# A change to a kernel

A Trainium2 kernel in raw Bass. Each change is traced through the code before it is run; then its result is given, and at the end why.

## The inputs

From the reference program:

~~~python
kernel_name = 'mk_gnn_preln_d1_gnn_r16_673c24'
~~~

The reference program's inputs, by name, type and shape:

~~~text
x: float32 [1024, 512]
src: int32 [16384]
dst: int32 [16384]
L0_gnn_cond: float32 [16, 256, 512]
L0_gnn_bn_w: float32 [512]
L0_gnn_bn_b: float32 [512]
L0_gnn_gcn_in_w: float32 [512, 512]
L0_gnn_gcn_in_b: float32 [512]
L0_gnn_gcn_out_w: float32 [512, 512]
L0_gnn_gcn_out_b: float32 [512]
L0_gnn_Wq: float32 [4, 512, 512]
L0_gnn_Wk: float32 [4, 512, 512]
L0_gnn_Wv: float32 [4, 512, 512]
L0_gnn_Wo: float32 [4, 512, 512]
L0_gnn_ln2_w: float32 [4, 512]
L0_gnn_ln2_b: float32 [4, 512]
L0_gnn_ln3_w: float32 [4, 512]
L0_gnn_ln3_b: float32 [4, 512]
L0_gnn_geglu_w: float32 [4, 512, 4096]
L0_gnn_geglu_b: float32 [4, 4096]
L0_gnn_ffo_w: float32 [4, 2048, 512]
L0_gnn_ffo_b: float32 [4, 512]
~~~

## The kernel

This version passes the check below. Parts that the changes do not touch are left out, as marked.

~~~python
import concourse.bass as bass
from concourse import mybir
from contextlib import ExitStack
def gnn_preln_kernel(
    nc: bass.Bass,
    x: bass.AP,
    src: bass.AP,
    dst: bass.AP,
    condT: bass.AP,
    pieces: bass.AP,
    cols: bass.AP,
    rows: bass.AP,
    out: bass.AP,
):
    f32 = mybir.dt.float32
    f32r = mybir.dt.float32r
    f16 = mybir.dt.float16
# ... lines 18 to 22 left out
    P = 128
    N, D = x.shape
    NT, KC = N // P, D // P
# ... lines 26 to 28 left out
    E = src.shape[0] * src.shape[1]
    CHUNKS = E // P
    HALF = N // 2
# ... lines 32 to 35 left out
    FIRST_PIECES = 10
    COL = {"bn_w": 0, "bn_b": 4, "ln2_w": 8, "ln2_b": 24, "ln3_w": 40, "ln3_b": 56, "geglu_b": 72}
    EPS = 1e-5
    FLUSHES = 3
# ... lines 40 to 45 stand in the diff
    ROUND = 1.5 * 2.0 ** 23
# ... lines 47 to 52 stand in the diff
        def sb(name, shape, dt, where=ctx):
            return where.enter_context(nc.sbuf_tensor(name, shape, dt))
        def sem(name):
            return ctx.enter_context(nc.semaphore(name))
        stage = sb("stage", [P, 2, 1024], f32)
        oT_hi = sb("oT_hi", [P, PAIRS, P], f32r)
        oT_lo = sb("oT_lo", [P, PAIRS, P], f32r)
        o_full = sb("o_full", [P, PAIRS, P], f32)
        full = sb("full", [P, 2, D], f32)
# ... lines 62 to 69 left out
        nmx = sb("nmx", [P, 2], f32)
        rsum = sb("rsum", [P, 2], f32)
        rinv = sb("rinv", [P, 2], f32)
        deg = sb("deg", [P, NT], f32)
        dinv = sb("dinv", [P, NT], f32)
        bn = sb("bn", [P, 8], f32)
        x_stats = sb("x_stats", [P, NT, 6], f32)
        x_mv = sb("x_mv", [P, NT, 2], f32)
        x_veps = sb("x_veps", [P, NT], f32)
# ... lines 79 to 84 stand in the diff
        def overlay(*uses):
            made = []
            for use in uses:
                with ExitStack() as where:
                    made.append([sb(*one, where) for one in use])
            big = max(sum(size(one) for one in use) for use in uses)
            ctx.enter_context(nc.sbuf_tensor(f"room_of_{uses[0][0][0]}", [P, big], mybir.dt.int8))
            return made
        def size(one):
            n = 2 if one[2] in (f16, i16) else 4
            for d in one[1][1:]:
                n *= d
            return n
        (h,), (oh_s, oh_d, iota0, iota1, shift, minus, before, ones16, ind, ge, per_col, need_row), (_, raw0) = overlay(
            [("h", [P, NT, D], f32)],
            [("oh_s", [P, RING, P], f16), ("oh_d", [P, RING, HALF], f16), ("iota0", [P, SLOTS + 1], f16),
             ("iota1", [P, HALF], f16), ("shift", [P, HALF], f16), ("minus", [P, P], f16),
# ... lines 102 to 109 stand in the diff
            [("over_wq_lo", [P, KC, D], f32), ("dig_l", [P, NT, HALF], f32), ("xs_b", [P, NT // 2, D], f32)])
        (at_hi,), cond, xT3 = overlay(
            [("at_hi", [P, NT, N], f32r)],
            [(f"cond{s}_{part}", [P, KC, 2 * M], f32r) for s in range(2) for part in ("hi", "lo")],
            [(f"xT3{s}_{part}", [P, KC, HALF], f32r) for s in range(2) for part in ("hi", "lo")])
        cond_hi, cond_lo, xT3_hi, xT3_lo = cond[0::2], cond[1::2], xT3[0::2], xT3[1::2]
        (at_lo,), (counts,), (z1, x1), (v_hi, v_lo), (wg_hi, wg_lo) = overlay(
            [("at_lo", [P, NT, N], f32r)],
# ... lines 118 to 121 left out
        (x0T,), (oh_s2, oh_d2), (at16,), (xs_2,), (kT_hi, kT_lo, pT), (wf_hi, wf_lo) = overlay(
            [("x0T", [P, KC, N], f32)],
            [("oh_s2", [P, RING, P], f16), ("oh_d2", [P, RING, HALF], f16)],
            [("at16", [P, NT, N], i16)],
            [("xs_2", [P, NT, D], f32)],
            [("kT_hi", [P, 2 * M], f32r), ("kT_lo", [P, 2 * M], f32r),
             ("pT", [P, 4, 2, P], f32r)],
            [("wf_hi", [P, 2, 2, D], f32r), ("wf_lo", [P, 2, 2, D], f32r)])
        (d_low, d_high), (xs_hi,), (at16b,), (pe_, pn, q_sb, z2, xT2_hi, xT2_lo), (f0_hi, f0_lo) = overlay(
            [("d_low", [P, CHUNKS, 32], f16), ("d_high", [P, 32, CHUNKS], f16)],
            [("xs_hi", [P, NT, D], f32r)],
            [("at16b", [P, NT, N], i16)],
            [("p_exp", [P, 2, M], f32), ("p_norm", [P, 2, M], f32), ("q_sb", [P, D], f32),
             ("z2", [P, D], f32), ("xT2_hi", [P, KC, P], f32r), ("xT2_lo", [P, KC, P], f32r)],
            [("f0_hi", [P, 2, N], f32r), ("f0_lo", [P, 2, N], f32r)])
        (xs_lo,), (z3,), (f1_hi, f1_lo) = overlay(
# ... lines 138 to 147 stand in the diff
        yT_lo = w_lo[:, 1:3].rearrange("p a c n -> p (a c n)").rearrange("p (k n) -> p k n", n=N)
        f_hi, f_lo = [f0_hi, f1_hi], [f0_lo, f1_lo]
        pos_in = dig_h[:, 0:2, :].rearrange("p a (c n) -> p (a c) n", n=P)
        strip = ind[:, :, :].rearrange("p b n -> p (b n)")[:, 0:HALF + 3 * P]
        one_of = [ind[:, 3, :], ind[:, 7, :]]
        upto = dig_l[:, 0, :].bitcast(f16).rearrange("p (b n) -> p b n", n=P)
        d5_i = dig_l[:, 1, 0:2 * CHUNKS].bitcast(i32).rearrange("p (a n) -> p a n", a=2)
        blk_i = dig_l[:, 2, 0:CHUNKS].bitcast(i32)
# ... lines 156 to 175 left out
        def low_of(t):
            return dig_l[:, t, 0:HALF // 2].bitcast(i16)
        def low_sum(t):
            return counts[:, t, 0:HALF // 2].bitcast(i16)
        def digit(words):
            return words.bitcast(i16).rearrange("p (n two) -> p n two", two=2)[:, :, 0]
        def xs_of(use, t):
            return xs_2[:, t, :] if use else (xs_a, xs_b)[t // (NT // 2)][:, t % (NT // 2), :]
# ... lines 184 to 189 stand in the diff
        cols_in, ends_in, row_in = sem("cols_in"), sem("ends_in"), sem("row_in")
        stage_in = [sem("stage_in0"), sem("stage_in1")]
        raw_in = sem("raw_in")
        res_in = [sem("res_in0"), sem("res_in1")]
        at_out, at_in, out_done = sem("at_out"), sem("at_in"), sem("out_done")
        waited = sem("waited")
        const_ok, iota_ok, before_ok = sem("const_ok"), sem("iota_ok"), sem("before_ok")
        ends_ok, ind_ok, d5_ok, pay_ok = sem("ends_ok"), sem("ind_ok"), sem("d5_ok"), sem("pay_ok")
        col_mm, col_ok, upto_ok, n_mm, need_ok = (sem("col_mm"), sem("col_ok"), sem("upto_ok"), sem("n_mm"),
# ... lines 199 to 207 stand in the diff
        x0_ok, x0_far, res_ok, x0_mm, x0T_ok = sem("x0_ok"), sem("x0_far"), sem("res_ok"), sem("x0_mm"), sem("x0T_ok")
        bn_ok, bnf_ok, y_far, y_hi, y_lo = sem("bn_ok"), sem("y_far"), sem("bnf_ok"), sem("y_hi"), sem("y_lo")
        c_hi, c_lo = sem("c_hi"), sem("c_lo")
        oh_ok, sign_ok, oh_used, a_hi, a_lo = sem("oh_ok"), sem("sign_ok"), sem("oh_used"), sem("a_hi"), sem("a_lo")
        a_digit, a_low, a_dec = sem("a_digit"), sem("a_low"), sem("a_dec")
        xs_lo_odd, agg_half = sem("xs_lo_odd"), sem("agg_half")
        deg_mm, deg_ok, dinv_ok = sem("deg_mm"), sem("deg_ok"), sem("dinv_ok")
        g_mm, xs_ok, xs_hi_ok, xs_lo_ok, agg_mm, gcn_ok = (
            sem("g_mm"), sem("xs_ok"), sem("xs_hi_ok"), sem("xs_lo_ok"), sem("agg_mm"), sem("gcn_ok"))
        hT_mm = sem("hT_mm")
        w_hi_ok, w_ok = sem("w_hi_ok"), sem("w_ok")
# ... lines 219 to 254 left out
        def _(sp):
            sp.dma_start(ends_i[:, 0, :], src).then_inc(ends_in, 16)
            sp.dma_start(ends_i[:, 1, :], dst).then_inc(ends_in, 16)
            for half in range(2):
                r = slice(half * NT // 2, (half + 1) * NT // 2)
                sp.dma_start(x1[:, r, :], x.rearrange("(t p) d -> p t d", p=P)[:, r, :]).then_inc(x_in[half], 16)
            sp.dma_start(cols_sb[:, :], cols).then_inc(cols_in, 16)
            sp.dma_start(bias_row[:, :], rows[0:1, :].partition_broadcast(P)).then_inc(row_in, 16)
# ... lines 263 to 278 left out
            sp.dma_start(at_s, at16[:, :, :].rearrange("p t n -> p (t n)")).then_inc(at_out, 16)
            for n in range(8, FIRST_PIECES):
                piece(n, n % 2)
            sp.wait_ge(w_ok, FIRST_PIECES)
# ... lines 283 to 288 left out
            sp.dma_start(bias_row[:, :], rows[1:2, :].partition_broadcast(P)).then_inc(row_in, 16)
            with sp.Fori(0, L) as l:
# ... lines 291 to 294 left out
                with sp.Fori(0, MG // 2) as j:
                    for a in range(2):
                        for r in range(4):
                            n = FIRST_PIECES + PIECES * l + 8 * j + 4 * a + r
                            sp.wait_ge(w_ok, n - 1)
                            sp.dma_start(stage[:, r % 2, :], pieces[n]).then_inc(stage_in[r % 2], 16)
                sp.wait_ge(h_bias, GROUPS * l + GROUPS)
                sp.dma_start(bias_row[:, :], rows[bass.ds(2 + l, 1), :].partition_broadcast(P)).then_inc(row_in, 16)
                sp.wait_ge(w_ok, FIRST_PIECES + PIECES * l + PIECES)
# ... lines 304 to 308 left out
            sp.wait_ge(w_ok, FIRST_PIECES + PIECES * L)
            for half, buf in enumerate((xs_a, xs_b)):
                r = slice(half * NT // 2, (half + 1) * NT // 2)
                sp.dma_start(buf[:, :, :], x.rearrange("(t p) d -> p t d", p=P)[:, r, :])\
                  .then_inc(res_in[half], 16)
# ... lines 314 to 320 left out
        def _(pool):
            pool.sem_inc(f_ok, 2)
            pool.sem_inc(x3_ok, 2)
            pool.memset(ident[:, :], 0.0).then_inc(const_ok, 1)
            pool.memset(mhalf[:, :], -0.5).then_inc(const_ok, 1)
            pool.wait_ge(const_ok, 2)
            pool.affine_select(out=ident[:, :], in_=ident[:, :], compare_op=ALU.not_equal, fill=1.0, base=0,
                               pattern=[[-1, P]], channel_multiplier=1).then_inc(const_ok, 1)
            pool.memset(ones16[:, :], 1.0).then_inc(const_ok, 1)
            pool.iota(iota0[:, :], pattern=[[1, SLOTS + 1]], base=0, channel_multiplier=0,
                      allow_small_or_imprecise_dtypes=True).then_inc(iota_ok, 1)
            pool.iota(index[:, :], pattern=[[1, 1]], base=1, channel_multiplier=1,
# ... lines 333 to 340 stand in the diff
                pool.wait_ge(rs, 2 * k + 1)
                pool.tensor_tensor(rstd[:, :], veps[:, :], mhalf[:, 0:1], ALU.pow).then_inc(rs, 1)
            def w_low(n, slot, hi, lo):
                pool.wait_ge(w_hi_ok, n + 1)
                pool.tensor_tensor(lo, stage[:, slot, :], bits(hi), ALU.subtract).then_inc(w_ok, 1)
            pool.wait_ge(d5_ok, 1)
            pool.wait_ge(iota_ok, 1)
            pool.tensor_tensor(d_low[:, :, :], d5[:, 0, :].unsqueeze(2).broadcast_to([P, CHUNKS, 32]),
                               iota0[:, 0:32].unsqueeze(1).broadcast_to([P, CHUNKS, 32]),
                               ALU.subtract).then_inc(d_low_ok, 1)
            for half in range(2):
                part = slice(half * NT // 2, (half + 1) * NT // 2)
                pool.wait_ge(x_ln, NT * half + NT)
                pool.tensor_scalar(x_veps[:, part], x_mv[:, part, 1], EPS, None, ALU.add).then_inc(x_rs, 1)
                pool.wait_ge(x_rs, 4 * half + 1)
                pool.tensor_tensor(x_rstd[:, part], x_veps[:, part], mhalf[:, part], ALU.pow).then_inc(x_rs, 1)
                pool.wait_ge(x_rs, 4 * half + 2)
                pool.tensor_tensor(x_nm[:, part], x_mv[:, part, 0], x_rstd[:, part], ALU.mult).then_inc(x_rs, 1)
                pool.wait_ge(x_rs, 4 * half + 3)
                pool.tensor_scalar(x_nm[:, part], x_nm[:, part], -1.0, None, ALU.mult).then_inc(x_rs, 1)
                if half == 0:
                    w_low(0, 0, attn_place(0, 0, 0), attn_place(1, 0, 0))
            pool.wait_ge(b_ln, 2 * KC)
            pool.tensor_scalar(x_veps[:, 0:KC], x_mv[:, 0:KC, 1], EPS, None, ALU.add).then_inc(b_rs, 1)
            pool.wait_ge(b_rs, 1)
            pool.tensor_tensor(x_veps[:, KC:2 * KC], x_veps[:, 0:KC], mhalf[:, 0:KC], ALU.pow).then_inc(b_rs, 1)
            pool.wait_ge(deg_ok, 1)
            pool.tensor_tensor(dinv[:, :], deg[:, :], mhalf[:, :], ALU.pow).then_inc(dinv_ok, 1)
            def zero_q():
                pool.memset(bits(qbd_hi[:, :, :, :]), 0.0).then_inc(qb_zero, 1)
                pool.memset(bits(qbd_lo[:, :, :, :]), 0.0).then_inc(qb_zero, 1)
            def xs_split(use, step):
                for t in range(0, NT, step):
# ... lines 374 to 382 stand in the diff
                    pool.wait_ge(x2_hi_ok, GROUPS * l + g + 1)
                    pool.tensor_tensor(xT2_lo[:, :, :].rearrange("p k n -> p (k n)"), full[:, 0, :],
                                       bits(xT2_hi[:, :, :].rearrange("p k n -> p (k n)")),
                                       ALU.subtract).then_inc(x2_ok, 1)
                rsqrt(norm0 + 1)
                x2_low(1)
                with pool.Fori(1, GROUPS - 1) as g:
                    rsqrt(norm0 + 2 * g)
# ... lines 391 to 400 left out
                def f_low(j, a, s):
                    half, c = s // 2, s % 2
                    pool.wait_ge(f_hi_ok, 32 * l + 8 * j + 4 * a + s + 1)
                    pool.tensor_tensor(f_lo[a][:, c, half * HALF:(half + 1) * HALF], ff[:, s % 2, :],
                                       bits(f_hi[a][:, c, half * HALF:(half + 1) * HALF]),
                                       ALU.subtract).then_inc(f_ok, 1)
# ... lines 407 to 435 left out
            for t in range(NT):
                pool.wait_ge(y_hi, KC + t + 1)
                pool.tensor_tensor(yT_lo[:, :, t * P:(t + 1) * P],
                                   full[:, t % 2, :].rearrange("p (k n) -> p k n", n=P),
                                   bits(yT_hi[:, :, t * P:(t + 1) * P]), ALU.subtract).then_inc(y_lo, 1)
            xs_split(1, 2)
        @block.scalar
        def _(act):
            def w_high(n, slot, place):
                wait_apart(act, stage_in[slot], 8 * n + (16 if slot == 0 else 8))
                act.activation(place, stage[:, slot, :], ACT.Copy).then_inc(w_hi_ok, 1)
            def cond_high(n, slot, part, raw):
                act.activation(cond_hi[slot][:, 2 * part:2 * part + 2, :].rearrange("p k n -> p (k n)"), raw[:, part, :],
                               ACT.Copy).then_inc(c_hi, 1)
            act.wait_ge(col_mm, 1)
            act.activation(per_col[:, :], ps[:, 0, 0:NT], ACT.Copy).then_inc(col_ok, 1)
            act.activation(deg[:, :], ps[:, 0, 0:NT], ACT.Copy).then_inc(col_ok, 1)
            act.wait_ge(col_ok, 2)
            act.wait_ge(before_ok, 1)
# ... lines 455 to 458 left out
            act.activation(need[0:NT, :], ps[0:NT, 1, 0:1], ACT.Copy, scale=1.0 / P, bias=(P - 1) / 2 / P)\
                .then_inc(need_ok, 1)
            act.wait_ge(need_ok, 1)
            act.activation(need[0:NT, :], need[0:NT, :], ACT.Copy, bias=ROUND).then_inc(need_ok, 1)
            act.wait_ge(need_ok, 2)
            act.activation(need_row[0:NT, :], need[0:NT, 0:1].broadcast_to([NT, P]), ACT.Copy, bias=-ROUND)\
# ... lines 465 to 474 stand in the diff
                               bias=x_nm[:, t:t + 1]).then_inc(x0_ok, 1)
            def x0T_of(t):
                act.wait_ge(x0_mm, t + 1)
# ... lines 478 to 480 left out
            def y_high(k):
                act.wait_ge(bn_ok, 3)
                act.activation(yT_hi[:, k, :], x0T[:, k, :], ACT.Identity, scale=bn[:, k:k + 1],
                               bias=bn[:, KC + k:KC + k + 1]).then_inc(y_hi, 1)
            def y_by_scalar(k):
                act.activation(y_place(k), x0T[:, k, :], ACT.Identity, scale=bn[:, k:k + 1],
                               bias=bn[:, KC + k:KC + k + 1]).then_inc(y_far, 1)
            def xs_high(use, t):
                act.wait_ge(xs_ok, NT * use + t + 1)
                act.activation(xs_hi[:, t, :], xs_of(use, t), ACT.Copy).then_inc(xs_hi_ok, 1)
# ... lines 491 to 495 left out
            def sign(c):
                if c >= RING:
                    act.wait_ge(oh_used, c - RING + 1)
                act.activation(oh_d[:, c % RING, 0:SLOTS + 1], iota0[:, :], ACT.Sign, scale=-1.0,
                               bias=chunk[:, c:c + 1])\
                    .then_inc(sign_ok, 1)
            def signs(first, end):
                for c in range(first, end):
# ... lines 504 to 507 left out
                z1_of(t)
            act.wait_ge(iota_ok, 1)
            act.wait_ge(pos_ok, 4)
# ... lines 511 to 519 stand in the diff
                    y_by_scalar(k)
                y_high(k)
            for t in range(NT):
                first = G_FIRST + 1 + G_STEP * t
                signs(first, min(first + G_STEP, CHUNKS))
# ... lines 525 to 527 left out
            def a_digits(f):
                place = [counts[:, t, HALF:N] if f == 0 else dig_h[:, t, :] for t in range(NT)]
                def cut_at(t):
                    if f == 2:
                        act.wait_ge(a_acc, 2 * t + 2)
# ... lines 533 to 540 stand in the diff
                    if f == 2 and t in (3, 5):
                        high(t // 2 - 1)
                if f == 2:
                    for t in range(2, NT):
# ... lines 545 to 570 left out
            act.wait_ge(agg_half, 1)
# ... lines 572 to 575 left out
            act.wait_ge(agg_mm, NT)
            with act.Fori(0, L) as l:
                def raw_here(n):
                    wait_apart(act, raw_in, 16 * GROUPS * l + 16 * n + 16)
                def v_high(u, mc, slot, bank=V_BANK):
                    act.wait_ge(v_mm, u + 1)
                    act.activation(v_hi[:, slot, mc, :], ps[:, bank, :], ACT.Copy).then_inc(v_hi_ok, 1)
                def k_high(u):
                    act.wait_ge(k_mm, u + 1)
                    act.activation(kT_hi[:, :], ps[:, K_BANK, :], ACT.Copy).then_inc(k_hi_ok, 1)
# ... lines 586 to 589 left out
                def q_copy(g):
                    act.wait_ge(q_mm, g + 1)
                    act.activation(q_sb[:, :], ps[:, Y_BANK, :], ACT.Copy, scale=Q_SCALE).then_inc(q_ok, 1)
# ... lines 593 to 603 left out
                def x3_high(t):
                    act.wait_ge(t3_mm, NT * l + t + 1)
                    wait_apart(act, x3_ok, NT * l + t + 1)
                    for k in range(KC):
                        last = act.activation(full[:, t % 2, k * P:(k + 1) * P],
                                              ps[:, T3_BANK[t], k * P:(k + 1) * P], ACT.Identity,
                                              scale=cols_sb[:, bass.ds(COL["ln3_w"] + KC * l + k, 1)],
                                              bias=cols_sb[:, bass.ds(COL["ln3_b"] + KC * l + k, 1)])
# ... lines 612 to 618 left out
                def unit(u, g, p, par, last=False, first=False, opens_last=False):
# ... lines 620 to 623 left out
                    for b in range(2):
                        e = act.activation(pe_[:, b, :], ps[:, S_BANK, b * M:(b + 1) * M], ACT.Exp,
                                           bias=nmx[:, b:b + 1], accum_out=rsum[:, b:b + 1])
# ... lines 627 to 688 left out
                def gelu(j, a, s, weights=True):
                    b = COL["geglu_b"] + 32 * l + 16 + 4 * j + 2 * a + s % 2
                    wait_apart(act, u_mm, 32 * l + 8 * j + 4 * a + s + 1)
                    act.activation(gel[:, s % 2, :], ps[:, step_bank(j, a, s, 1), :], ACT.Gelu,
                                   bias=cols_sb[:, bass.ds(b, 1)]).then_inc(gel_ok, 1)
                    if weights:
                        w_high(FIRST_PIECES + PIECES * l + 8 * j + 4 * a + 2 + s, s % 2, mlp_place(0, j, a, s))
                def f_high(j, a, s):
                    half, c = s // 2, s % 2
# ... lines 698 to 722 left out
            act.wait_ge(w_ok, FIRST_PIECES + PIECES * L)
# ... lines 724 to 730 left out
            for t in range(NT):
                act.activation(at_hi[:, t, :], at16b[:, t, :], ACT.Copy, bias=FLUSHES * MID_LOW)\
                    .then_inc(a_hi, 1)
            act.wait_ge(a_lo, 2 * NT)
# ... lines 735 to 743 left out
        def _(dve):
# ... lines 745 to 754 left out
                dve.wait_ge(ln, 2 * k + 2)
                dve.wait_ge(rs, 2 * k + 2)
            def norm(k, parts):
                norm_stats(k, parts)
# ... lines 759 to 764 stand in the diff
            dve.tensor_scalar(d5_i[:, 0, :], ends_i[:, 1, :], 31, None, ALU.bitwise_and).then_inc(ends_ok, 1)
            dve.tensor_scalar(d5_i[:, 1, :], ends_i[:, 1, :], 5, None, ALU.logical_shift_right).then_inc(ends_ok, 1)
            dve.wait_ge(ends_ok, 1)
            for b in range(NT):
                last = dve.tensor_scalar(ind[:, b, :], blk_i, float(b), None, ALU.is_equal)
            last.then_inc(ind_ok, 1)
            dve.wait_ge(ends_ok, 4)
            dve.tensor_copy(d5[:, :, :], d5_i).then_inc(d5_ok, 1)
            dve.tensor_scalar(pay_half[:, :, 1], ends_i[:, 1, :], 1.0, -0.5, ALU.add, ALU.mult).then_inc(pay_ok, 1)
            dve.tensor_scalar(pay_half[:, :, 0], low_i[:, :], -0.5, None, ALU.mult).then_inc(pay_ok, 1)
            dve.tensor_scalar(lane_of, iota1[:, 0:P], P + 0.5, None, ALU.subtract).then_inc(pay_ok, 1)
            def x_stats_of(half):
                tiles = range(half * NT // 2, (half + 1) * NT // 2)
                dve.wait_ge(x_in[half], 16)
# ... lines 779 to 782 left out
                dve.wait_ge(x_ln, NT * half + NT // 2)
# ... lines 784 to 797 left out
            dve.tensor_reduce(pos, pos_in.rearrange("p b c -> p c b"), AX.X, ALU.add).then_inc(pos_ok, 1)
            dve.wait_ge(pos_ok, 2)
            dve.tensor_scalar(chunk_up, pos, 1.0 / P, ROUND, ALU.mult, ALU.add).then_inc(pos_ok, 1)
            dve.wait_ge(pos_ok, 3)
            dve.tensor_scalar(chunk[:, :], chunk_up, ROUND, 0.5, ALU.subtract, ALU.add).then_inc(pos_ok, 1)
            dve.wait_ge(pos_ok, 4)
            dve.scalar_tensor_tensor(lane[:, :], chunk[:, :], -float(P), pos, ALU.mult, ALU.add).then_inc(pos_ok, 1)
            def strips():
                dve.memset(strip[:, 0:3 * P], 0.0).then_inc(strip_ok, 1)
                dve.tensor_scalar(strip[:, 3 * P:], iota1[:, :], index[:, 0:1], None, ALU.is_equal).then_inc(strip_ok, 1)
# ... lines 808 to 813 left out
            def batch_stats(half):
                dve.wait_ge(x0T_ok, NT // 2 * (half + 1))
                for k in range(KC):
                    last = dve.bn_stats(x_stats[:, 2 * k + half, :], x0T[:, k, half * HALF:(half + 1) * HALF])
                last.then_inc(b_ln, KC // 2)
                if half:
                    dve.wait_ge(b_ln, KC)
                    for k in range(KC):
                        dve.bn_aggr(x_mv[:, k, :], x_stats[:, 2 * k:2 * k + 2, :].rearrange("p a s -> p (a s)"))\
                            .then_inc(b_ln, 1)
            def batch_scale():
                dve.wait_ge(b_rs, 2)
# ... lines 826 to 830 left out
                dve.tensor_tensor(sh, x_mv[:, 0:KC, 0], sc, ALU.mult).then_inc(bn_ok, 1)
                dve.wait_ge(bn_ok, 2)
                dve.tensor_tensor(sh, cols_sb[:, COL["bn_b"]:COL["bn_b"] + KC], sh, ALU.subtract).then_inc(bn_ok, 1)
            def scatter(c):
                if c >= RING:
                    dve.wait_ge(oh_used, c - RING + 1)
                dve.tensor_scalar(oh_d[:, c % RING, 2 * P:4 * P].bitcast(f32), lane_of, lane[:, c:c + 1],
                                  pay_word[:, c:c + 1], ALU.is_equal, ALU.mult).then_inc(oh_ok, 1)
# ... lines 839 to 844 left out
            def xs_low(t):
                dve.wait_ge(xs_hi_ok, t + 1)
                dve.tensor_tensor(xs_lo[:, t, :], xs_of(0, t), bits(xs_hi[:, t, :]), ALU.subtract).then_inc(xs_lo_ok, 1)
            def first_w_low(n):
                dve.wait_ge(w_hi_ok, n + 1)
                which = max(n - 2, 0) // 2
                dve.tensor_tensor(attn_place(1, which, n % 2), stage[:, n % 2, :], bits(attn_place(0, which, n % 2)),
                                  ALU.subtract).then_inc(w_ok, 1)
# ... lines 853 to 861 stand in the diff
                    .then_inc(bnf_ok, 1)
            def y_low(k):
                if k < 2:
                    dve.wait_ge(bnf_ok, k + 1)
                else:
                    dve.wait_ge(y_far, k - 1)
                dve.wait_ge(y_hi, k + 1)
                dve.tensor_tensor(yT_lo[:, k, :], y_place(k), bits(yT_hi[:, k, :]), ALU.subtract).then_inc(y_lo, 1)
            def scatters(first, end):
                for c in range(first, end):
                    scatter(c)
            x_stats_of(1)
            dve.wait_ge(pay_ok, 3)
            dve.wait_ge(pos_ok, 5)
            scatters(0, 8)
            for t in range(4, NT):
# ... lines 878 to 900 stand in the diff
                    dve.tensor_scalar(ge[0:NT, :], iota0[0:NT, 0:SLOTS], first_c[0:NT, 0:1], None, ALU.is_ge)\
                        .then_inc(ge_ok, 1)
                if c == 64:
                    dve.wait_ge(ge_mm, 1)
                    dve.tensor_scalar(bank_i[0:1, :], ps[0:1, 3, 0:SLOTS], float(HALF), -float(HALF),
                                      ALU.mult, ALU.add).then_inc(bank_ok, 1)
                if c in range(G_FIRST + G_STEP + 4, CHUNKS, G_STEP):
                    xs_low((c - G_FIRST - G_STEP - 4) // G_STEP)
# ... lines 909 to 914 left out
            dve.tensor_tensor(to_1, ps[:, 0, 1:SLOTS + 1], to, ALU.subtract).then_inc(srt_ok, 1)
            dve.tensor_tensor(of, ps[:, 1, 1:SLOTS + 1], of, ALU.subtract).then_inc(srt_ok, 1)
            dve.wait_ge(srt_ok, 4)
            dve.tensor_scalar(upper, to_1, HALF + 1.0, None, ALU.is_ge).then_inc(srt_ok, 1)
            dve.tensor_scalar(w, to_1, 1.0, None, ALU.is_ge).then_inc(srt_ok, 1)
            dve.wait_ge(srt_ok, 6)
            dve.scalar_tensor_tensor(to, upper, -float(HALF), to_1, ALU.mult, ALU.add).then_inc(srt_ok, 1)
            dve.scalar_tensor_tensor(w, upper, DIGIT - 1.0, w, ALU.mult, ALU.add).then_inc(srt_ok, 1)
            dve.wait_ge(srt_ok, 8)
            dve.tensor_scalar(minus_of, of, -1.0, None, ALU.mult).then_inc(srt_ok, 1)
# ... lines 925 to 934 left out
            def take_low(f, t):
                dve.wait_ge(a_digit, NT * f + t + 1)
                if f == 0:
                    dve.scalar_tensor_tensor(low_sum(t), digit(counts[:, t, HALF:N]), -DIGIT, ps[:, t, :],
                                             ALU.mult, ALU.add).then_inc(a_low, 1)
                else:
                    dve.scalar_tensor_tensor(low_of(t), digit(dig_h[:, t, :]), -DIGIT, ps[:, t, :],
                                             ALU.mult, ALU.add).then_inc(a_low, 1)
            def add_middle(t):
                low, high = low_sum(t), counts[:, t, HALF:N]
                dve.wait_ge(a_low, NT + t + 1)
                dve.tensor_tensor(low, low, low_of(t), ALU.add).then_inc(a_acc, 1)
                dve.tensor_tensor(high, digit(high), digit(dig_h[:, t, :]), ALU.add).then_inc(a_acc, 1)
            def at_low(t, use=0):
                dve.wait_ge(a_hi, NT * use + t + 1)
                dve.scalar_tensor_tensor(at_lo[:, t, :], (at16, at16b)[use][:, t, :], FLUSHES * MID_LOW,
                                         bits(at_hi[:, t, :]), ALU.add, ALU.subtract).then_inc(a_lo, 1)
            def add_last(t):
# ... lines 953 to 955 left out
                dve.wait_ge(a_low, NT * FLUSHES - NT + t + 1)
                dve.tensor_tensor(at16[:, t, low], low_of(t), low_sum(t), ALU.add).then_inc(a_dec, 1)
# ... lines 958 to 980 left out
                take_low(last, t)
            add_last(2)
            for t in range(2, NT):
# ... lines 984 to 990 stand in the diff
            dve.wait_ge(c_lo, 2)
            def gcn(use):
                if use:
                    for half in range(2):
                        for t in range(half * NT // 2, (half + 1) * NT // 2):
                            dve.wait_ge(g_mm, NT * use + t + 1)
                            dve.tensor_scalar(xs_of(use, t), ps[:, t, :], dinv[:, t:t + 1], None, ALU.mult)\
                                .then_inc(xs_ok, 1)
                        for t in range(half * NT // 2 + 1, (half + 1) * NT // 2, 2):
# ... lines 1000 to 1008 stand in the diff
                    dve.scalar_tensor_tensor(h[:, t, :], ps[:, t, :], dinv[:, t:t + 1], bias_row[:, :],
                                             ALU.mult, ALU.add).then_inc(gcn_ok, 1)
                    if not use and t == 1:
                        dve.wait_ge(gcn_ok, 1)
                        norm_stats(0, [h[:, 0, :]])
                    if use:
                        dve.wait_ge(gcn_ok, NT + t + 1)
                        dve.wait_ge(x1_ok, t + 1)
                        dve.tensor_tensor(h[:, t, :], h[:, t, :], z_end(t), ALU.add).then_inc(res_ok, 1)
            def z2_of(g, k, place=z2):
                norm_wait(k)
                dve.tensor_scalar(place[:, :], h[:, g, :], mv[:, 0:1], rstd[:, 0:1],
                                  ALU.subtract, ALU.mult).then_inc(z2_ok, 1)
# ... lines 1022 to 1024 left out
            with dve.Fori(0, L) as l:
                norm0 = 2 * NT * l
                def v_low(u, mc, slot, bank=V_BANK):
                    dve.wait_ge(v_hi_ok, u + 1)
                    dve.tensor_tensor(v_lo[:, slot, mc, :], ps[:, bank, :], bits(v_hi[:, slot, mc, :]),
                                      ALU.subtract).then_inc(v_ok, 1)
# ... lines 1031 to 1227 left out
        def _(pe):
            def product(bank, steps, first=True, last=True):
                n = len(steps)
                for i, (l_hi, l_lo, r_hi, r_lo) in enumerate(steps):
                    pe.matmul(bank, l_hi, r_hi, start=(first and i == 0), stop=False)
                    pe.matmul(bank, l_hi, r_lo, start=False, stop=False)
                    end = pe.matmul(bank, l_lo, r_hi, start=False, stop=(last and i == n - 1))
                return end
            pe.wait_ge(const_ok, 4)
# ... lines 1237 to 1251 left out
            pe.wait_ge(before_ok, 1)
# ... lines 1253 to 1272 left out
            for c in range(CHUNKS):
# ... lines 1274 to 1277 left out
                    last = pe.matmul(ps[:, a, 0:SLOTS + 1], codes[:, :, 1 - a], oh_d[:, c % RING, 0:SLOTS + 1],
                                     start=(c == 0), stop=(c == CHUNKS - 1))
                last.then_inc(oh_used, 1)
                if c == 7:
# ... lines 1282 to 1288 stand in the diff
                    last.then_inc(deg_mm, 1)
                if c == 48:
                    pe.wait_ge(ge_ok, 1)
                    pe.matmul(ps[0:1, 3, 0:SLOTS], ones16[0:NT, 0:1], ge[0:NT, :], start=True, stop=True)\
                        .then_inc(ge_mm, 1)
                if c in range(G_FIRST, G_FIRST + G_STEP * NT, G_STEP):
                    t = (c - G_FIRST) // G_STEP
                    if t == 0:
                        pe.wait_ge(y_lo, KC)
                        pe.wait_ge(w_ok, 2)
# ... lines 1299 to 1315 left out
            pe.wait_ge(const_ok, 6)
            for j in range(FLUSH * FLUSHES):
                if j % FLUSH == 0:
                    open_sums(j // FLUSH)
                if j % RING == 0:
                    _, at = nc.values_load_multi_w_load_instructions(
                        bank_i[0:1, j:j + RING], engines=[mybir.EngineType.PE], min_val=0, max_val=N // P * HALF - HALF,
# ... lines 1323 to 1325 left out
                if coded_by_scalar(j):
                    pe.wait_ge(code_ok, codes_by_scalar(j))
                pe.wait_ge(oh_ok, n + 1)
# ... lines 1329 to 1364 stand in the diff
                def k_product(u, p, slot):
                    r = slice(p * P, (p + 1) * P)
                    product(ps[:, K_BANK, :], [(w_hi[:, 1, k, r], w_lo[:, 1, k, r],
                                                cond_hi[slot][:, k, :], cond_lo[slot][:, k, :])
# ... lines 1369 to 1437 left out
                def mlp_product(j, a, s, v, r=slice(0, HALF)):
                    half, c = s // 2, s % 2
# ... lines 1440 to 1565 left out
def _arrays(inputs):
    import numpy as np
    a = {n.replace("L0_gnn_", ""): np.asarray(v) for n, v in inputs.items()}
    D = a["x"].shape[1]
    P, L = 128, a["Wq"].shape[0]
# ... lines 1571 to 1584 left out
    rows = np.concatenate([a["gcn_in_b"][None], a["ffo_b"], a["gcn_out_b"][None]])
# ... lines 1586 to 1602 left out
~~~

## The check

Each version is built for the chip and then run in the instruction-level simulator with its race detector on. The run must end, and the outputs must be finite and agree with the reference within bounds. A version can fail by a data race, a semaphore race, a deadlock, NaN or inf, wrong values, a read of memory that it has not written, or a refusal by the build. The simulator fills memory that was never written with NaN and refuses most reads of bytes that still belong to an earlier tile.

## Change 1, to the kernel above

~~~diff
--- before.py
+++ after.py
@@ -40,6 +40,7 @@
     FLUSH = (CHUNKS + NT - 1) // FLUSHES
     SLOTS = CHUNKS + NT
     RING = 8
+    HEAVY, PICKS = 1024.0, 32
     G_FIRST, G_STEP = 15, 14
     DIGIT, MID_LOW, MID_HIGH = 5776.0, 2880.0, 2880.0
     SHIFT, MINUS = 545.0, -238.5
@@ -47,6 +48,7 @@
     Q_SCALE = 0.125
     assert NT == GROUPS and L * 32 == 128 and FLUSH * FLUSHES == CHUNKS + NT - 1 and CHUNKS == P
     assert MID_LOW == MID_HIGH
+    assert (E + N) * (1 + 2.0 ** -8) < HEAVY * (PICKS - 1)
     assert P * SHIFT * MINUS == -(MID_LOW + DIGIT * MID_HIGH) and FLUSH * P + 1 <= 2 * MID_LOW + 1
     assert (FLUSH * P + 1) * DIGIT - DIGIT * MID_HIGH - MID_LOW < 2.0 ** 24 and MID_LOW + DIGIT * MID_HIGH < 2.0 ** 24
     with ExitStack() as ctx:
@@ -79,6 +81,12 @@
         x_rstd = sb("x_rstd", [P, NT], f32)
         index = sb("index", [P, 1], f32)
         need = sb("need", [P, 1], f32)
+        rows_sum = sb("rows_sum", [P, NT], f32)
+        heavy = sb("heavy", [P, NT], f16)
+        seat = sb("seat", [P, NT], f32)
+        seats = sb("seats", [P, PICKS], f32)
+        steps = sb("steps", [P, 32], f32)
+        stairs = sb("stairs", [P, 33], f32)
         x_nm = sb("x_nm", [P, NT], f32)
         first_c = sb("first_c", [P, 1], f32)
         start_c = sb("start_c", [P, NT], f32)
@@ -102,8 +110,10 @@
              ("before", [P, P], f16), ("ones16", [P, P], f16), ("ind", [P, NT, P], f16),
              ("ge", [P, SLOTS], f16), ("per_col", [P, NT], f16), ("need_row", [P, P], f16)],
             [("over_h", [P, 2, 1024], f32), ("raw0", [P, 2, 1024], f32)])
-        (w_hi,), (_, dig_h, xs_a) = overlay(
+        (w_hi,), (_, pick1, lo_c1, xs_c1), (_, dig_h, xs_a) = overlay(
             [("w_hi", [P, 4, KC, D], f32r)],
+            [("over_w", [P, KC, D], f32), ("pick1", [P, NT, PICKS], f32r), ("lo_c1", [P, N], f32r),
+             ("xs_c1", [P, D], f32r)],
             [("over_wq_hi", [P, KC, D], f32), ("dig_h", [P, NT, HALF], f32), ("xs_a", [P, NT // 2, D], f32)])
         (w_lo,), (_, dig_l, xs_b) = overlay(
             [("w_lo", [P, 4, KC, D], f32r)],
@@ -138,10 +148,13 @@
             [("xs_lo", [P, NT, D], f32r)],
             [("z3", [P, NT, D], f32)],
             [("f1_hi", [P, 2, N], f32r), ("f1_lo", [P, 2, N], f32r)])
-        (ends_i, low_i, pay, d5, chunk, lane, srt, bank_i), (qbd_hi, qbd_lo), (gel, ff) = overlay(
+        (ends_i, low_i, pay, d5, chunk, lane, srt, bank_i), (pick0, lo_c0, xs_c0, later, ones_u), (
+            qbd_hi, qbd_lo), (gel, ff) = overlay(
             [("ends_i", [P, 2, CHUNKS], i32), ("low_i", [P, CHUNKS], i32), ("pay", [P, 2, CHUNKS], f32),
              ("d5", [P, 2, CHUNKS], f16), ("chunk", [P, CHUNKS], f32),
              ("lane", [P, CHUNKS], f32), ("srt", [P, 4, SLOTS], f32), ("bank_i", [P, SLOTS], i32)],
+            [("pick", [P, NT, PICKS], f32r), ("lo_c", [P, N], f32r), ("xs_c", [P, D], f32r), ("later", [P, P], f16),
+             ("ones_u", [P, P], f16)],
             [("qbd_hi", [P, PAIRS, 2, P], f32r), ("qbd_lo", [P, PAIRS, 2, P], f32r)],
             [("gel", [P, 2, D], f32), ("ff", [P, 2, D], f32)])
         yT_hi = w_hi[:, 1:3].rearrange("p a c n -> p (a c n)").rearrange("p (k n) -> p k n", n=N)
@@ -184,6 +197,7 @@
         ps = ctx.enter_context(nc.psum_tensor("ps", [P, 8, 512], f32))
         sums = ps[:, :, :].rearrange("p a n -> p (a n)")
         K_BANK, V_BANK, S_BANK, T_BANK, PV_BANK, X_BANK, Y_BANK = 0, 1, 2, 3, 4, 6, 7
+        pick, lo_c, xs_c = (pick0, pick1), (lo_c0, lo_c1), (xs_c0, xs_c1)
         pos, chunk_up = ps[:, 7, 0:CHUNKS], ps[:, 7, CHUNKS:2 * CHUNKS]
         at_s = nc.dram_tensor("at_s", [P, NT * N], i16, kind="Internal").ap()
         x_in = [sem("x_in0"), sem("x_in1")]
@@ -199,9 +213,11 @@
                                                   sem("need_ok"))
         strip_ok, a_acc = sem("strip_ok"), sem("a_acc")
         start_mm, start_ok, rank_mm, pos_ok = sem("start_mm"), sem("start_ok"), sem("rank_mm"), sem("pos_ok")
+        heavy_ok, order_mm, seat_ok, pick_ok, pick_mm, picked = (
+            sem("heavy_ok"), sem("order_mm"), sem("seat_ok"), sem("pick_ok"), sem("pick_mm"), sem("picked"))
         code_ok, square_ok = sem("code_ok"), sem("square_ok")
         ge_ok, ge_mm, bank_ok, srt_ok = sem("ge_ok"), sem("ge_mm"), sem("bank_ok"), sem("srt_ok")
-        d_apart_ok, d_low_ok, d_oh_ok, b_ln, b_rs = sem("d_apart_ok"), sem("d_low_ok"), sem("d_oh_ok"), sem("b_ln"), sem("b_rs")
+        d_apart_ok, steps_ok, stairs_ok, d_low_ok, d_oh_ok, b_ln, b_rs = sem("d_apart_ok"), sem("steps_ok"), sem("stairs_ok"), sem("d_low_ok"), sem("d_oh_ok"), sem("b_ln"), sem("b_rs")
         ln = sem("ln")
         rs = sem("rs")
         x_ln, x_rs, x1_ok, x_end_ok = sem("x_ln"), sem("x_rs"), sem("x1_ok"), sem("x_end_ok")
@@ -333,8 +349,13 @@
                       allow_small_or_imprecise_dtypes=True).then_inc(iota_ok, 1)
             pool.iota(iota1[:, :], pattern=[[1, HALF]], base=1, channel_multiplier=0,
                       allow_small_or_imprecise_dtypes=True).then_inc(iota_ok, 1)
+            pool.iota(steps[:, :], pattern=[[-2, 32]], base=1, channel_multiplier=0,
+                      allow_small_or_imprecise_dtypes=True).then_inc(steps_ok, 1)
             pool.memset(shift[:, :], SHIFT).then_inc(const_ok, 1)
             pool.memset(minus[:, :], MINUS).then_inc(const_ok, 1)
+            pool.iota(seats[:, :], pattern=[[1, PICKS]], base=1, channel_multiplier=0,
+                      allow_small_or_imprecise_dtypes=True).then_inc(iota_ok, 1)
+            pool.memset(ones_u[:, :], 1.0).then_inc(const_ok, 1)
             def rsqrt(k):
                 wait_apart(pool, ln, 2 * k + 2)
                 pool.tensor_scalar(veps[:, :], mv[:, 1:2], EPS, None, ALU.add).then_inc(rs, 1)
@@ -374,9 +395,9 @@
                     pool.wait_ge(xs_hi_ok, NT * use + t + 1)
                     pool.tensor_tensor(xs_lo[:, t, :], xs_of(use, t), bits(xs_hi[:, t, :]), ALU.subtract)\
                         .then_inc(xs_lo_ok, 1)
-            pool.wait_ge(a_lo, NT)
+            rsqrt(0)
+            pool.wait_ge(agg_mm, NT)
             zero_q()
-            rsqrt(0)
             with pool.Fori(0, L) as l:
                 norm0 = 2 * NT * l
                 def x2_low(g):
@@ -465,10 +486,11 @@
                 .then_inc(need_ok, 1)
             def d_apart(first, end):
                 for v in range(first, end):
-                    last = act.activation(d_high[:, v, :], d5[:, 1, :], ACT.Copy, bias=-float(v))
+                    last = act.activation(d_high[:, v, :], d5[:, 1, :], ACT.Sign, scale=2.0, bias=steps[:, v:v + 1])
                 last.then_inc(d_apart_ok, 1)
             act.wait_ge(d5_ok, 1)
-            d_apart(0, 20)
+            act.wait_ge(steps_ok, 1)
+            d_apart(0, 18)
             def z1_of(t):
                 act.wait_ge(x_rs, 4)
                 act.activation(z1[:, t, :], x1[:, t, :], ACT.Identity, scale=x_rstd[:, t:t + 1],
@@ -511,9 +533,9 @@
             signs(0, 8)
             for t in range(4):
                 x0T_of(t)
-            d_apart(20, 32)
             for t in range(4, NT):
                 x0T_of(t)
+            d_apart(18, 32)
             signs(8, G_FIRST + 1)
             for k in range(KC):
                 if k >= 2:
@@ -533,8 +555,8 @@
                     act.activation(place[t], ps[:, t, :], ACT.Copy, bias=ROUND, scale=1 / DIGIT).then_inc(a_digit, 1)
                 def high(t):
                     act.wait_ge(a_dec, t + 1)
-                    act.activation(at_hi[:, t, :], at16[:, t, :], ACT.Copy, bias=FLUSHES * MID_LOW)\
-                        .then_inc(a_hi, 1)
+                    act.activation(at_hi[:, t, :], at16[:, t, :], ACT.Copy, bias=FLUSHES * MID_LOW,
+                                   accum_out=rows_sum[:, t:t + 1]).then_inc(a_hi, 1)
                 act.wait_ge(oh_used, CHUNKS + FLUSH * (f + 1))
                 for t in range(NT):
                     cut_at(t)
@@ -759,6 +781,7 @@
                 norm_wait(k)
             dve.wait_ge(iota_ok, 3)
             dve.tensor_scalar(before[:, :], iota1[:, 0:P], index[:, 0:1], None, ALU.is_gt).then_inc(before_ok, 1)
+            dve.tensor_scalar(later[:, :], iota1[:, 0:P], index[:, 0:1], None, ALU.is_gt).then_inc(before_ok, 1)
             dve.wait_ge(ends_in, 32)
             dve.tensor_scalar(blk_i, ends_i[:, 0, :], 7, None, ALU.logical_shift_right).then_inc(ends_ok, 1)
             dve.tensor_scalar(low_i[:, :], ends_i[:, 0, :], P - 1, None, ALU.bitwise_and).then_inc(ends_ok, 1)
@@ -853,9 +876,6 @@
             def low_equal():
                 dve.wait_ge(d_low_ok, 1)
                 dve.tensor_scalar(d_low[:, :, :], d_low[:, :, :], 0.0, None, ALU.is_equal).then_inc(d_oh_ok, 1)
-            def high_equal():
-                dve.wait_ge(d_apart_ok, 2)
-                dve.tensor_scalar(d_high[:, :, :], d_high[:, :, :], 0.0, None, ALU.is_equal).then_inc(d_oh_ok, 1)
             def y_of(k):
                 dve.wait_ge(bn_ok, 3)
                 dve.tensor_scalar(y_place(k), x0T[:, k, :], bn[:, k:k + 1], bn[:, KC + k:KC + k + 1], ALU.mult, ALU.add)\
@@ -878,23 +898,27 @@
                 z1_by_vector(t)
             low_equal()
             batch_stats(0)
-            scatters(8, 11)
             batch_stats(1)
-            dve.wait_ge(w_ok, 1)
-            first_w_low(1)
-            high_equal()
-            scatters(11, G_FIRST + 1)
+            scatters(8, G_FIRST + 1)
             batch_scale()
             for k in range(2):
                 y_of(k)
-            for k in range(KC):
+            for k in range(2):
+                y_low(k)
+            dve.wait_ge(w_ok, 1)
+            first_w_low(1)
+            for k in range(2, KC):
                 y_low(k)
             for c in range(G_FIRST + 1, CHUNKS):
                 scatter(c)
                 if c == G_FIRST + 6:
                     dve.wait_ge(deg_mm, 1)
+                    dve.tensor_scalar(stairs[0:32, 0:32], ps[0:32, 2, 0:32], 0.5, None, ALU.mult).then_inc(stairs_ok, 1)
+                    dve.tensor_scalar(stairs[0:32, 32:33], ps[0:32, 2, 0:1], -0.5, None, ALU.mult).then_inc(stairs_ok, 1)
+                    dve.wait_ge(stairs_ok, 2)
                     for q in range(4):
-                        last = dve.tensor_scalar(deg[32 * q:32 * q + 32, :], ps[0:32, 2, q:32:4], 1.0, None, ALU.add)
+                        last = dve.scalar_tensor_tensor(deg[32 * q:32 * q + 32, :], stairs[0:32, q:32:4], 1.0,
+                                                        stairs[0:32, q + 1:33:4], ALU.add, ALU.subtract)
                     last.then_inc(deg_ok, 1)
                 if c == 40:
                     strips()
@@ -984,7 +1008,28 @@
                 if t + 1 < NT:
                     add_last(t + 1)
                 at_low(t)
-            for n in range(4, FIRST_PIECES):
+            def pick_rows(use):
+                dve.wait_ge(seat_ok, 1)
+                dve.wait_ge(iota_ok, 4)
+                dve.tensor_tensor(pick[use][:, :, :], seats[:, :].unsqueeze(1).broadcast_to([P, NT, PICKS]),
+                                  seat[:, :].unsqueeze(2).broadcast_to([P, NT, PICKS]), ALU.is_equal)\
+                    .then_inc(pick_ok, 1)
+            def take_picked(use, n):
+                dve.wait_ge(pick_mm, 3 * use + n + 1)
+                out = xs_c[use][0:PICKS, :] if n == 2 else lo_c[use][0:PICKS, n * HALF:(n + 1) * HALF]
+                dve.tensor_copy(out, ps[0:PICKS, NT - 1, :]).then_inc(picked, 1)
+            dve.wait_ge(a_hi, NT)
+            dve.tensor_scalar(heavy[:, :], rows_sum[:, :], HEAVY, None, ALU.is_ge).then_inc(heavy_ok, 1)
+            first_w_low(4)
+            dve.wait_ge(order_mm, 1)
+            dve.wait_ge(heavy_ok, 1)
+            dve.scalar_tensor_tensor(seat[:, :], ps[:, NT - 1, 0:NT], 1.0, heavy[:, :], ALU.add, ALU.mult)\
+                .then_inc(seat_ok, 1)
+            pick_rows(0)
+            for n in range(5, 8):
+                first_w_low(n)
+                take_picked(0, n - 5)
+            for n in range(8, FIRST_PIECES):
                 first_w_low(n)
             for part in range(2):
                 cond_low(0, 0, part, raw0)
@@ -1000,9 +1045,13 @@
                             dve.wait_ge(xs_hi_ok, NT * use + t + 1)
                             dve.tensor_tensor(xs_lo[:, t, :], xs_of(use, t), bits(xs_hi[:, t, :]), ALU.subtract)\
                                 .then_inc(xs_lo_odd, 1)
+                    pick_rows(1)
+                    take_picked(1, 0)
                     for t in range(NT):
                         dve.wait_ge(x_end_ok, t + 1)
                         dve.scalar_tensor_tensor(z_end(t), z_end(t), 0.0, x_end(t), ALU.max, ALU.add).then_inc(x1_ok, 1)
+                    for n in range(1, 3):
+                        take_picked(1, n)
                 dve.wait_ge(row_in, 16 if use == 0 else 16 * (L + 2))
                 for t in range(NT):
                     dve.wait_ge(agg_mm, NT * use + t + 1)
@@ -1282,7 +1331,8 @@
                     for t in range(4, NT):
                         x_transpose(t)
                 if c == G_FIRST:
-                    pe.wait_ge(d_oh_ok, 2)
+                    pe.wait_ge(d_oh_ok, 1)
+                    pe.wait_ge(d_apart_ok, 2)
                     for e in range(CHUNKS):
                         last = pe.matmul(ps[0:32, 2, 0:32], d_low[:, e, :], d_high[:, :, e], start=(e == 0),
                                          stop=(e == CHUNKS - 1))
@@ -1329,36 +1379,93 @@
                 pe.matmul(sums[:, bass.ds(at[j % RING], HALF)], s_place[:, slot, :], d_place[:, slot, :],
                           start=False, stop=False, skip_group_check=True).then_inc(oh_used, 1)
             def aggregate(use):
+                spare = NT - 1
                 def one(s, t):
                     r = slice(t * P, (t + 1) * P)
-                    return product(ps[:, t, :], [(at_hi[:, s, r], at_lo[:, s, r], xs_hi[:, s, :], xs_lo[:, s, :])],
-                                   first=(s == 0), last=(s == NT - 1))
+                    pe.matmul(ps[:, t, :], at_hi[:, s, r], xs_hi[:, s, :], start=(s == 0), stop=False)
+                    return pe.matmul(ps[:, t, :], at_hi[:, s, r], xs_lo[:, s, :], start=False, stop=False)
+                def half(t, which):
+                    for s in range(which * NT // 2, (which + 1) * NT // 2):
+                        last = one(s, t)
+                    return last
+                def lower(t):
+                    pe.matmul(ps[:, t, :], lo_c[use][0:PICKS, t * P:(t + 1) * P], xs_c[use][0:PICKS, :],
+                              start=False, stop=True).then_inc(agg_mm, 1)
                 def has(s):
+                    pe.wait_ge(a_hi, NT * use + s + 1)
                     if use:
                         pe.wait_ge((xs_lo_ok, xs_lo_odd)[s % 2], (NT if s % 2 == 0 else 0) + s // 2 + 1)
-                        pe.wait_ge(a_lo, NT + s + 1)
                     else:
-                        pe.wait_ge(a_lo, s + 1)
                         pe.wait_ge(xs_lo_ok, s + 1)
                 def free(t):
                     if use:
                         pe.wait_ge(xs_ok, NT * use + t + 1)
                     else:
                         pe.wait_ge(a_low, NT * FLUSHES - NT + t + 1)
-                for s, tiles in ((0, range(0, 6)), (1, range(0, 6)), (0, range(6, NT)), (1, range(6, NT)),
-                                 (2, range(NT)), (3, range(NT))):
+                def order():
+                    free(spare)
+                    pe.wait_ge(const_ok, 7)
+                    pe.wait_ge(before_ok, 2)
+                    pe.wait_ge(heavy_ok, 1)
+                    pe.matmul(ps[:, spare, 0:NT], later[:, :], heavy[:, :], start=True, stop=False)
+                    for n in range(1, NT):
+                        last = pe.matmul(ps[:, spare, n:NT], ones_u[:, :], heavy[:, 0:NT - n], start=False,
+                                         stop=(n == NT - 1))
+                    last.then_inc(order_mm, 1)
+                def gather(n):
+                    if n == 0:
+                        free(spare)
+                        pe.wait_ge(pick_ok, use + 1)
+                        pe.wait_ge(a_lo, NT * use + NT)
+                    else:
+                        pe.wait_ge(picked, 3 * use + n)
+                    for s in range(NT):
+                        rows = xs_hi[:, s, :] if n == 2 else at_lo[:, s, n * HALF:(n + 1) * HALF]
+                        last = pe.matmul(ps[0:PICKS, spare, :], pick[use][:, s, :], rows, start=(s == 0),
+                                         stop=(s == NT - 1))
+                    last.then_inc(pick_mm, 1)
+                for s, tiles in ((0, range(0, 6)), (1, range(0, 6)), (0, range(6, spare)), (1, range(6, spare)),
+                                 (2, range(spare)), (3, range(spare))):
                     has(s)
                     for t in tiles:
                         if s == 0:
                             free(t)
-                        last = one(s, t)
-                last.then_inc(agg_half, 1)
+                        one(s, t)
+                    if use and (s, len(tiles)) == (1, 6):
+                        gather(0)
+                if use:
+                    gather(1)
                 for s in range(NT // 2, NT):
                     has(s)
-                for t in range(NT):
-                    for s in range(NT // 2, NT):
-                        last = one(s, t)
-                    last.then_inc(agg_mm, 1)
+                if use == 0:
+                    half(0, 1)
+                    half(1, 1)
+                    order()
+                    for t in range(2, 5):
+                        half(t, 1)
+                        gather(t - 2)
+                    half(5, 1)
+                    pe.wait_ge(picked, 3)
+                    half(spare, 0).then_inc(agg_half, 1)
+                    for t in range(0, 6):
+                        lower(t)
+                    half(6, 1)
+                    lower(6)
+                    half(spare, 1)
+                    lower(spare)
+                else:
+                    half(0, 1)
+                    gather(2)
+                    half(1, 1)
+                    pe.wait_ge(picked, 6)
+                    lower(0)
+                    lower(1)
+                    for t in range(2, spare):
+                        half(t, 1)
+                        lower(t)
+                    for which in range(2):
+                        half(spare, which)
+                    lower(spare)
             aggregate(0)
             pe.wait_ge(gcn_ok, V_BANK + 2)
             with pe.Fori(0, L) as l:
~~~

### Trace

1. Hunks in order.
 - Constants HEAVY=1024, PICKS=32, plus an assert.
 - Six small SBUF tensors: rows_sum, heavy, seat, seats, steps, stairs.
 - pick1, lo_c1, xs_c1 go in the w_hi room; pick0, lo_c0, xs_c0, later, ones_u in the ends_i/qbd room.
 - Eight new semaphores.
 - Pool: two iotas, a memset, and `rsqrt(0)` before a later `zero_q()`.
 - ACT: `d_apart` by Sign and later in the queue; `accum_out` in `high`.
 - DVE: `later`, no `high_equal`, moved scatters and `first_w_low(1)`, `stairs`, heavy/seat/pick/take.
 - PE: deg wait, and `aggregate` rewritten with bank 7 as `spare`.

2. Shapes. P=128, CHUNKS=128 and NT*HALF fit NT=8, N=1024, D=512, KC=4, SLOTS=136, E=16384. The assert gives 17408*1.0039 ≈ 17476 < 31744. Heavy rows number at most 17, so 32 seats suffice.

3. Does the ends_i room hold live bytes under the new names? Old layout: ends_i 0-1024, low_i to 1536, pay to 2560, d5 to 3072, chunk to 3584, lane to 4096, srt to 6272, bank_i to 6816. New layout: pick 0-1024, lo_c to 5120, xs_c to 7168, later to 7424, ones_u to 7680. The two tensors written early sit above 6816, clear of the live ones. The qbd pair and gel/ff are 8192 each if PAIRS=4, so the room does not grow.

4. The other three are written late. pick0 follows `dve.wait_ge(seat_ok, 1)`, which follows order_mm from PE, issued after all flush matmuls. PE had read bank_i, and the codes from srt, by then. lo_c0 and xs_c0 follow pick_mm. The old readers are behind these.

5. Pool's qbd memsets overwrite the same room. `pool.wait_ge(agg_mm, NT)` needs eight increments; `lower` runs for t=0..5, 6, 7, and the eighth is the last read of lo_c0/xs_c0. Does `rsqrt(0)` ahead of it block? It needs the ln from `norm_stats(0, ...)` inside gcn at t=1, which follows agg_mm. PE needs nothing from Pool's zeroing there. No cycle.

6. Counts. const_ok: ident, mhalf, affine, ones16, shift, minus, ones_u = 7, matching `wait_ge(const_ok, 7)`; the earlier 6 still means minus. iota_ok: iota0, index, iota1, seats = 4, matching the wait; the wait for 3 still covers iota1. steps has its own semaphore. before_ok reaches 2, both from DVE, before first, later second.

7. Degree arithmetic. steps[v] = 1-2v, so Sign(2d+1-2v) is +1 for d≥v and -1 below; it is never 0. The bank 2 sum at v is (count≥v) - (count<v). Column 0 is the total, so stairs[32] = -total/2 is the right value at v=32. stairs[v]-stairs[v+1] is the count at v. For q=3, 3:32:4 and 4:33:4 both have 8 entries; for q=0, 1:33:4 ends at 29, also 8. The +1 stays. Both SBUF inputs start at partition 0, and `stairs_ok` ≥ 2 covers the same-engine read after write.

8. Removing `high_equal` removes the second `d_oh_ok`, through which PE knew that `d_high` was written: DVE had waited d_apart_ok 2 first. Is it replaced? `pe.wait_ge(d_apart_ok, 2)` is met by ACT's second `d_apart`, now after all `x0T_of`. ACT is strict FIFO, so that closes. d_low has d_oh_ok 1 from `low_equal`.

9. New startup order. batch_stats(1) needs x0T_ok 8; PE issues transposes 4-7 at c==7, which needs oh_ok 8, signs 0-7, DVE's z1 4-7 and ACT's x0T 0-3. ACT does x0T 4-7 before signs 8. PE at c=15 needs d_apart, signs and scatters to 15, all issued without waiting for c=15. y_lo and w_ok 2 then follow from DVE. No cycle is visible.

10. Heavy rows. `accum_out=rows_sum[:, t:t + 1]` sums the decoded counts, and DVE waits a_hi 8 before reading. A row sum under 1024 keeps every entry under 1024; the change relies on at_lo being zero there. The Trainium skill does not state f32r's mantissa. Dropping the light rows' lo·hi term then costs nothing.

11. order(): iota1[m]=m+1 and index=p+1, so later selects p<m, the rank within a tile. The n loop adds heavy[:, 0:NT-n] to columns n..7, all earlier tiles. The first matmul starts 0:8, so the later adds land on set bits, as the PSUM page requires. seat = (rank+1)*heavy, so light rows get 0 and match no seat in 1..32.

12. Bank 7, use 0. free(7) waits a_low 24, whose take_low followed ACT's a_digit. order_mm gates DVE's seat read; pick_ok gates gather(0). gather(1) and (2) wait picked 1 and 2, and `half(spare, 0)` waits picked 3. No PE write meets a DVE read in that bank. Gather output is 32 partitions by 512 columns; lo_c and xs_c rows 0:32 are fully written before `lower` reads K=32.

13. Deadlock through DVE? take_picked(0,n) sits between first_w_low 5, 6, 7. PE's gathers need a_lo 8, xs_lo_ok 8 and the picks, all ahead on DVE. ACT's agg_half wait now depends on first_w_low(7), hence on w_high(7). The lines that place w_high 4-7 are left out, but they likely stand ahead of that wait.

14. agg_half. cond slot 0 covers at_hi tiles 0-3, given equal 8 KiB parts. Tiles 0-6 read s=0..3 in the opening loop and spare in `half(spare, 0)`, which raises it. Remaining at_hi reads are s=4..7. Closed.

15. Use 1. pick1 8192-9216, lo_c1 to 13312, xs_c1 to 15360 lie inside yT_hi = w_hi[1:3]. DVE has waited g_mm for all 8 tiles before pick_rows(1), so PE's reads, and Pool's before them, are over. xs_a begins at 24576. The definitions of z_end and x_end are left out, so an overlap with those cannot be tested.

16. Use 1 order: gather(0) at (1, six tiles), take 0, x_end work, take 1 and 2; PE waits picked 4, 5, 6. a_lo 16 is met earlier, since ACT waits it at `act.wait_ge(a_lo, 2 * NT)`. Even xs_lo come from Pool, odd from DVE before the pick.

17. Added SBUF is about 470 bytes; the total cannot be formed. The names rows and out are shadowed only locally.

18. Forecast: no fault met. The riskiest access is the Pool zeroing of qbd over pick0/lo_c0/xs_c0, closed by `pool.wait_ge(agg_mm, NT)`. What remains open is z_end's place against pick1.

Verdict before the run: it passes the check (chance of passing: 80 in 100).

### Result

The version passed the check.

## Why change 1 passed

A near version failed with a data race:

~~~text
RaceCondition: Single-core race (core 0)
WRITE(dig_l) without proper synchronization with prior op WRITE(w_lo) which is DVE instruction #88, but this WRITE is only synchronized with DVE instructions through #86.
Prior Instruction I-2600 : DVE TensorTensor wait:S[y_hi]>=2 out=[dt.float32r@w_lo_set+3072:[[8192, 128], [1, 1024]]] in=[dt.float32@x1_set+1024:[[4096, 128], [1, 1024]], dt.float32@w_hi_set+3072:[[8192, 128], [1, 1024]]] op=AluOpType.subtract  update:S[y_lo]++1
[cut]
~~~

From that version to this one:

~~~diff
--- before.py
+++ after.py
@@ -87,4 +87,5 @@
         seats = sb("seats", [P, PICKS], f32)
         steps = sb("steps", [P, 32], f32)
+        stairs = sb("stairs", [P, 33], f32)
         x_nm = sb("x_nm", [P, NT], f32)
         first_c = sb("first_c", [P, 1], f32)
@@ -197,5 +198,4 @@
         sums = ps[:, :, :].rearrange("p a n -> p (a n)")
         K_BANK, V_BANK, S_BANK, T_BANK, PV_BANK, X_BANK, Y_BANK = 0, 1, 2, 3, 4, 6, 7
-        stairs = dig_l[:, 3, 0:33]
         pick, lo_c, xs_c = (pick0, pick1), (lo_c0, lo_c1), (xs_c0, xs_c1)
         pos, chunk_up = ps[:, 7, 0:CHUNKS], ps[:, 7, CHUNKS:2 * CHUNKS]
~~~

The easiest place to break is the home of `stairs`. It is written at `c == G_FIRST + 6`, while y is still in use, and here `stairs = sb("stairs", [P, 33], f32)` gives it bytes of its own.

The near version had `stairs = dig_l[:, 3, 0:33]`. By the code, `dig_l` follows an 8192-byte filler in the room of `w_lo`, and `yT_lo` is `w_lo[:, 1:3]`, so both cover bytes 8192 to 24576. Row 3 of `dig_l` starts at byte 14336, element 3584. I-2600 writes 1024 elements from `w_lo_set+3072`: `y_low(1)`, elements 3072 to 4095.

The other party is printed only as WRITE(dig_l). The diff moves nothing but `stairs` and the fault is gone, so it is one of the two `stairs` writes, likely the first. Its wait, `dve.wait_ge(deg_mm, 1)`, proves nothing about `y_lo`: PE issues the deg sum before `pe.wait_ge(y_lo, KC)`. Queue order on DVE did not satisfy the detector. That rule comes from the message; the VectorE page likewise says program order alone does not make a same-engine read-after-write safe.

Ordering alone would likely not have saved it. Offset 512 within k=1 is the start of tile 4's columns, which PE likely reads at c = 15 + 4·14 = 71, long after c = 21 (not run; the product lines are left out).

On a chip. No chip run of this version is shown, and a pass in the simulator leaves that open.

The trace in hindsight. Step 7 decided the `stairs` arithmetic and the read after write through `stairs_ok`, and steps 1 and 17 count `stairs` as a tensor of its own, but no step said that its home matters, which is where the near version failed; step 18 ranked the qbd zeroing as riskiest instead. Steps 3 to 5, 12 and 14 close the other reused rooms and bank 7 with correct sums. Step 13 rested on left-out `w_high` lines, step 15 on the unseen `z_end` and `x_end`, step 16 on the unprinted place of the second `at_low`, and step 10 on the width of f32r. The pass settles these for the simulator and this input only.

To carry over. When a change adds a small scratch tensor written mid-kernel, work out in bytes which overlaid views share its home, and check that each is dead, by a wait and not by queue position, at that write.
